# A change to a kernel

A Trainium2 kernel in raw Bass. Each change is traced through the code before it is run; then its result is given, and at the end why.

## The inputs

From the reference program:

~~~python
kernel_name = 'mk_decoder_postln_d1_seqx_r8_2cd312'
~~~

The reference program's inputs, by name, type and shape:

~~~text
x: float32 [16, 256, 128]
ctx_768: float32 [16, 64, 96]
mask_BxS_bk0: bool [16, 256]
L0_attn_Wq: float32 [128, 128]
L0_attn_bq: float32 [128]
L0_attn_Wk: float32 [128, 128]
L0_attn_bk: float32 [128]
L0_attn_Wv: float32 [128, 128]
L0_attn_bv: float32 [128]
L0_attn_gamma: float32 [128]
L0_attn_beta: float32 [128]
L0_xattn_Wq: float32 [128, 128]
L0_xattn_Wkv: float32 [256, 96]
L0_ffn_ln1_w: float32 [2, 128]
L0_ffn_ln1_b: float32 [2, 128]
L0_ffn_ln2_w: float32 [2, 128]
L0_ffn_ln2_b: float32 [2, 128]
L0_ffn_wq: float32 [2, 128, 128]
L0_ffn_wk: float32 [2, 128, 128]
L0_ffn_wv: float32 [2, 128, 128]
L0_ffn_wo: float32 [2, 128, 128]
L0_ffn_bq: float32 [2, 128]
L0_ffn_bk: float32 [2, 128]
L0_ffn_bv: float32 [2, 128]
L0_ffn_bo: float32 [2, 128]
L0_ffn_gate_w: float32 [2, 128, 8]
L0_ffn_gate_b: float32 [2, 8]
L0_ffn_e_w1: float32 [2, 8, 128, 512]
L0_ffn_e_b1: float32 [2, 8, 512]
L0_ffn_e_w2: float32 [2, 8, 512, 128]
L0_ffn_e_b2: float32 [2, 8, 128]
~~~

## The kernel

This version passes the check below. Parts that the changes do not touch are left out, as marked.

~~~python
from contextlib import ExitStack
import numpy as np
import concourse.bass as bass
from concourse import mybir
ALU = mybir.AluOpType
ACT = mybir.ActivationFunctionType
AX = mybir.AxisListType
F32 = mybir.dt.float32
F32R = mybir.dt.float32r
U8 = mybir.dt.uint8
U32 = mybir.dt.uint32
P = 128
B = 16
T = 256
NT = T // P
C = 128
# ... lines 17 to 34 left out
BIG = float(2 ** 32)
HIDE = -1.0e30
LANES = 3
RING = 12
class AT:
    gather = -37
    fetch = -29
    prepare = -23
# ... lines 43 to 45 left out
    split = -15
# ... lines 47 to 57 left out
class Unit:
    def __init__(self, kind, wq, wk, wv, wo=None, bq=None, bk=None, bk2=None, bv2=None, bo2=None, ln_w=None, ln_b=None):
        self.kind, self.n, self.attend, self.groups = kind, ROUNDS[kind], ATTEND[kind], PV_GROUPS[kind]
        self.outputs = self.attend + self.n + PV_LAG
# ... lines 62 to 65 left out
    def __init__(self, sem, units, per=1):
        self.sem, self.before, total = sem, [], 0
# ... lines 68 to 70 left out
    def at(self, g, n=1):
        return self.before[g] + n
# ... lines 73 to 78 left out
    def sem(self, g):
        return self.sems[g % len(self.sems)]
    def at(self, g):
        return self.value[g]
class Bank:
    def __init__(self, tensor):
        self.tensor, self.sem, self.value = tensor, None, 0
# ... lines 86 to 89 left out
        self.sem, self.value = sem, value
# ... lines 91 to 106 left out
def decoder(nc, ins, out):
    top = ExitStack()
    with top:
# ... lines 110 to 133 left out
        keeps = const("keeps", [P, B, NT])
        keybias = const("keybias", [P, B, NT])
# ... lines 136 to 146 left out
        resid = [const(f"resid{n}", [P, NT, C]) for n in range(LANES)]
# ... lines 148 to 152 left out
        AO = [const(f"ao{n}", [P, NT, C]) for n in range(2)]
        res = [const(f"res{n}", [P, NT, C]) for n in range(2)]
        normed = const("normed", [P, NT, C])
        offset = const("offset", [P, NT, C])
        aoT = const("aoT", [P, T])
        denom = const("denom", [P, NT, 8, 2])
        sums, gone = const("sums", [P, NT]), const("gone", [P, NT])
        keep2 = [const(f"keep2_{n}", [P, NT, 2]) for n in range(2)]
        norms = {n: [const(f"{what}_{n}", [P, NT] + more) for what, more in
                     (("stats", [6]), ("meanvar", [2]), ("vareps", []), ("rstd", []))] for n in ("pre", "post", "last", "route")}
# ... lines 163 to 169 left out
        for n in ("a_gamma", "a_beta"):
            w[n] = const(n, [P, C])
        for n in w:
            early.append((w[n][:], ins[n].to_broadcast([P, C]) if n in ("a_gamma", "a_beta") else ins[n]))
# ... lines 174 to 188 left out
        late += [(w["m0_gw"][:], ins["m0_gw"]), (w["m0_gb"][:], ins["m0_gb"].to_broadcast([P, E]))]
# ... lines 190 to 230 left out
        def ones_against_maxima(dve, n, heads=S4):
            for a in range(heads):
                i = dve.tensor_scalar(K[n][MROW:MREND, 4 * a:4 * a + 4, :],
                                      max_rows[MROW:MREND, 0:1, None].to_broadcast([MREND - MROW, S4, T]),
                                      max_rows[MROW:MREND, 1 + a:2 + a], None, ALU.mult)
            return i
        setup_ctx = ExitStack()
        with setup_ctx, nc.Block() as block:
# ... lines 239 to 287 left out
            def _(dve):
# ... lines 289 to 295 left out
                dve.tensor_reduce(max_rows[:, 1:1 + S4], max_row_part[:], AX.X, ALU.add).then_inc(sem_setup, 1)
# ... lines 297 to 324 left out
        for g, U in enumerate(units):
            at = first_slot[g - 1] + units[g - 1].n + (3 if units[g - 1].kind == "ctx" else 0) if g % (3 * B) else 0
            if g % (3 * B):
                last = units[g - 1]
                at = max(at, first_slot[g - 1] + last.attend + last.n - U.attend,
                         first_slot[g - 1] + last.outputs + OUTPUT_SLOTS[last.kind] - U.outputs - 2)
            if g % (3 * B) >= LANES:
                before = units[g - LANES]
                at = max(at, first_slot[g - LANES] + before.attend + before.n - 1 - AT.stack)
            first_slot.append(at)
        def signal(name, per=1):
            return Signal(semaphore(name), units, per)
        def transfers(name, lanes_of, per):
            return LaneSignal([semaphore(f"{name}{n}") for n in range(lanes_of)], units, per)
        fetched, resid_loaded, stored = transfers("fetched", LANES, 1), transfers("resid_loaded", LANES, 1), transfers("stored", 2, 1)
        windows_stored, stacked = transfers("windows_stored", 2, S4), transfers("stacked", LANES, S4 + 1)
        maxrows_placed = transfers("maxrows_placed", LANES, S4)
        tok_by_dve, tok_by_pool = signal("tok_by_dve", {"self": 1, "ffn": 1}), signal("tok_by_pool", {"ctx": 1})
        transposed, src_ready = signal("transposed"), signal("src_ready")
        projected, qk_taken = signal("projected"), signal("qk_taken")
        high_ready, split_ready, high_copied = signal("high_ready"), signal("split_ready"), signal("high_copied")
        values_projected, values_taken = signal("values_projected"), signal("values_taken")
        scores_ready, max_taken = signal("scores_ready", ROUNDS), signal("max_taken", ROUNDS)
        maxparts_ready, maxT_ready, maxrows_taken = signal("maxparts_ready"), signal("maxT_ready"), signal("maxrows_taken")
        st_ready, exp_done = signal("st_ready", ROUNDS), signal("exp_done", ROUNDS)
        masked = signal("masked", {"self": 12, "ffn": 12})
        pv_done = signal("pv_done", {kind: groups[-1] for kind, groups in PV_GROUPS.items()})
        o_taken, oT_ready, ao_ready = signal("o_taken"), signal("oT_ready"), signal("ao_ready")
        aoT_ready, aoT_taken, y_ready = (signal(n, {"ffn": 1}) for n in ("aoT_ready", "aoT_taken", "y_ready"))
        res_ready = signal("res_ready")
        norm_var = {"pre": signal("pre_var", {"ffn": 1}), "post": signal("post_var", {"self": 1}),
                    "last": signal("last_var", {"self": 1, "ctx": 1})}
        norm_rstd = {"pre": signal("pre_rstd", {"ffn": 1}), "post": signal("post_rstd", {"self": 1}),
                     "last": signal("last_rstd", {"self": 1, "ctx": 1})}
        norm_var["route"], norm_rstd["route"] = signal("route_var", {"ffn": 1}), signal("route_rstd", {"ffn": 1})
        def by_sequence(name, lanes_of=0, per=1):
            if lanes_of:
                return LaneSignal([semaphore(f"{name}{n}") for n in range(lanes_of)], [None] * B, per)
            return Signal(semaphore(name), [None] * B, per)
        routed_ready, route_transposed, route_src = (by_sequence(n) for n in ("routed_ready", "route_transposed", "route_src"))
        logits_ready, gap_ready, gate_ready = (by_sequence(n) for n in ("route_logits_ready", "route_gap_ready", "route_gate_ready"))
        mask_ready, ranks_ready, ranks_taken = (by_sequence(n) for n in ("route_mask_ready", "route_ranks_ready", "route_ranks_taken"))
        slots_ready, scattered = by_sequence("slots_ready"), by_sequence("scattered", 2, NT * K2)
        gathered_ready, combined = by_sequence("gathered_ready", LANES, NT * K2), by_sequence("combined")
        def parts_of(g):
            if units[g].kind != "ctx":
                return W[:]
            flat = W[:].rearrange("p w t -> p (w t)")[:, g % 2 * 1024:g % 2 * 1024 + WIN * (T + TC)]
            return flat.rearrange("p (w t) -> p w t", w=WIN)
        def tok_ready(g):
# ... lines 375 to 380 stand in the diff
        relaid = [stage * B + n for stage in (1, 2) for n in range(LANES)]
        keys_relaid = semaphore("keys_relaid")
        def ctx_keys(g):
            flat = K[g % LANES][:, 0:S4, :].rearrange("p h t -> p (h t)")
            return flat.rearrange("p (s a k) -> p s a k", s=S4, a=S4)
        def routes(g):
            return 2 * B <= g < 3 * B
        def step(instruction):
            dve_steps[0] += 1
            instruction.then_inc(dve_step, 1)
        def settle(dve):
            dve.wait_ge(dve_step, dve_steps[0])
        def source(g):
            seq, stage = g % B, g // B
            pair = (seq % 2, seq // 2)
            if stage == 0:
                return ins["x"][seq].rearrange("(n t) c -> t n c", t=P), None
            if stage == 1:
                return scratch_x1[seq], g - B
            if stage == 2:
                return scratch_x2[pair[0]][pair[1]], g - B
            return scratch_a[pair[0]][pair[1]], g - B
        def target(g):
            seq, stage = g % B, g // B
            if stage == 0:
                return scratch_x1[seq]
            return (scratch_x2 if stage == 1 else scratch_a)[seq % 2][seq // 2]
        def sp_fetch(sp, g):
            src, by = source(g)
            if g >= LANES:
                sp.wait_ge(*tok_ready(g - LANES))
            if g - LANES >= 3 * B:
                sp.wait_ge(combined_stored.sem(g % B - LANES), combined_stored.at(g % B - LANES))
            if by is not None:
                sp.wait_ge(stored.sem(by), stored.at(by))
            sp.dma_start(xin[g % LANES][:], src).then_inc(fetched.sem(g), 16)
            yield
        def sp_spread(sp, g):
            n = T + TC if units[g].kind == "ctx" else 2 * T
            sp.wait_ge(split_ready.sem, split_ready.at(g))
            sp.wait_ge(high_copied.sem, high_copied.at(g))
            if g >= 2:
                sp.wait_ge(stacked.sem(g - 2), stacked.at(g - 2))
            for a in range(S4):
                sp.dma_start(windows[g % 2][a].rearrange("w r t -> r w t")[:, :, 0:n],
# ... lines 426 to 447 left out
        def sp_resid(sp, g):
# ... lines 449 to 454 left out
            sp.dma_start(resid[g % LANES][:], src).then_inc(resid_loaded.sem(g), 16)
# ... lines 456 to 476 left out
        def sp_stages(g):
            U, at = units[g], first_slot[g]
            combined = ((AT.prepare, 2, sp_combined),) if g >= 3 * B else ()
            spread = () if U.kind == "ctx" else ((AT.spread, 1, sp_spread),)
            return combined + spread + ((AT.fetch - (6 if U.kind == "ctx" else 0), 2, sp_fetch), (AT.stack, 1, sp_stack),
                    (U.n + 2, 0, sp_maxrows), (U.attend + 2, 2, sp_resid), (U.outputs + OUTPUT_SLOTS[U.kind] + 1, 2, sp_store))
        def pe_transpose(pe, g):
            X, U = tokens, units[g]
# ... lines 485 to 488 left out
            if U.kind == "self":
                for t in range(NT):
                    i = pe.transpose(X[0:2, T + t * P:T + (t + 1) * P], keep2[g % 2][:, t, :], ident[:])
# ... lines 492 to 521 left out
        def pe_scores(pe, g):
            U, keys, queries = units[g], K[g % LANES], Q[g % LANES]
            pe.wait_ge(stacked.sem(g), stacked.at(g))
            for r in range(U.n):
# ... lines 526 to 534 left out
                else:
                    s, t, u = SCORE_ROUNDS[r]
                    if t == 0:
                        pe.matmul(bank[:], queries[0:MROW, s, 0:P], keys[0:MROW, s::S4, 0:P], start=True, stop=False)
                        i = pe.matmul(bank[:], ident_r[:], hide[:, None, :].to_broadcast([P, 4, P]),
                                      start=False, stop=True)
                    else:
                        pe.matmul(bank[:], queries[0:MROW, s, P:T], keys[0:MROW, 8 * u + s:8 * u + 8:S4, :],
                                  start=True, stop=False)
                        i = pe.matmul(bank[:].rearrange("p (h k) -> p h k", h=2)[:, :, P:T], ident_r[:],
                                      hide[:, None, :].to_broadcast([P, 2, P]), start=False, stop=True)
# ... lines 546 to 549 left out
        def pe_maxima(pe, g):
            bank = maxima_bank(g)
            X = bank.tensor
# ... lines 553 to 621 left out
        def pe_outputs(pe, g):
            X, U = mixed, units[g]
# ... lines 624 to 646 left out
        def pe_route(pe, g):
# ... lines 648 to 655 left out
            X = mixed
# ... lines 657 to 673 left out
        def pe_stages(g):
            U = units[g]
            route = ((U.outputs + 15, 3, pe_route),) if routes(g) else ()
            return route + ((AT.transpose, 3, pe_transpose), (AT.project, 3, pe_project), (AT.values_in[U.kind], 3, pe_values_in),
                    (0, 0, pe_scores), (U.n + 1, 2, pe_maxima), (U.attend, 1, pe_attend),
                    (U.attend + PV_LAG, 2, pe_values), (U.outputs + 1, 3, pe_outputs))
        def act_source(act, g):
            X, U = tokens, units[g]
# ... lines 682 to 702 left out
        def act_project(act, g):
            X, U = tokens, units[g]
# ... lines 705 to 741 left out
        def act_attend(act, g):
            U, seq = units[g], g % B
            for r in range(U.n):
# ... lines 745 to 749 left out
                if U.kind == "self":
                    bias["bias"] = keybias[:, seq, 0:1] if r % 6 < 4 else keybias[:, seq, 1:2]
# ... lines 752 to 777 left out
        def act_stages(g):
            U = units[g]
            route = ((U.outputs + 16, 1, act_route),) if routes(g) else ()
            spread = ((AT.spread + 1, 2, act_spread),) if U.kind == "ctx" else ()
            return route + spread + ((AT.transpose, 1, act_source), (AT.project, 1, act_project), (AT.values_in[U.kind], 1, act_values_in),
                    (U.n + 1, 1, act_maxima), (U.attend, 0, act_attend), (U.outputs - 1, 1, act_outputs))
        def norm_begin(dve, which, g, z, eps, weight=None):
# ... lines 785 to 787 left out
            step(i)
# ... lines 789 to 793 left out
            step(i)
            settle(dve)
            dve.tensor_scalar(vareps[:], meanvar[:, :, 1], eps, None, ALU.add).then_inc(norm_var[which].sem, 1)
            yield
            if weight is not None:
                for t in range(NT):
                    i = dve.scalar_tensor_tensor(normed[:, t, :], z[:, t, :], meanvar[:, t, 0:1], weight[:],
                                                 ALU.subtract, ALU.mult)
                step(i)
        def norm_end(dve, which, g, z, to):
            stats, meanvar, vareps, rstd = norms[which]
            dve.wait_ge(norm_rstd[which].sem, norm_rstd[which].at(g))
            for t in range(NT):
                i = dve.tensor_scalar(to[:, t, :], z[:, t, :], meanvar[:, t, 0:1], rstd[:, t:t + 1],
                                      ALU.subtract, ALU.mult)
            return i
        def dve_relay(dve, g):
            n = g % LANES
            if g >= LANES:
                dve.wait_ge(st_ready.sem, st_ready.at(g - LANES, units[g - LANES].n))
            step(dve.memset(K[n][0:MREND, 0:S4, :].bitcast(F32), 0.0))
            settle(dve)
            if units[g].kind == "ctx":
                for a in range(S4):
                    i = dve.tensor_scalar(ctx_keys(g)[MROW:MREND, :, a, :],
                                          max_rows[MROW:MREND, 0:1, None].to_broadcast([MREND - MROW, S4, TC]),
                                          max_rows[MROW:MREND, 1 + a:2 + a], None, ALU.mult)
            else:
                i = ones_against_maxima(dve, n, 1)
            i.then_inc(keys_relaid, 1)
            yield
        def dve_prepare(dve, g):
            U, x, seq = units[g], xin[g % LANES], g % B
            if U.kind == "ctx":
                return
            dve.wait_ge(fetched.sem(g), fetched.at(g))
            if g >= 3 * B:
                dve.wait_ge(gathered_ready.sem(seq), gathered_ready.at(seq))
                for k in range(K2):
                    for t in range(NT):
                        i = dve.scalar_tensor_tensor(x[:, t, :], gathered[g % LANES][:, t, k, :], gates[:, seq, t, k:k + 1],
                                                     x[:, t, :], ALU.mult, ALU.add)
                    if k == 0:
                        step(i)
                        settle(dve)
                i.then_inc(combined.sem, 1)
                yield
                dve.wait_ge(combined.sem, combined.at(seq))
            if U.kind == "ffn":
                yield from norm_begin(dve, "pre", g, x, 1e-5)
            if U.kind == "self":
                step(dve.tensor_reduce(sums[:], x[:], AX.X, ALU.add))
                settle(dve)
                step(dve.tensor_scalar(gone[:], sums[:], 0.0, None, ALU.is_equal))
                settle(dve)
                if g >= 2:
                    dve.wait_ge(transposed.sem, transposed.at(g - 2))
                dve.tensor_scalar(keybias[:, seq], gone[:], -BIG, None, ALU.mult)
                dve.tensor_scalar(keep2[g % 2][:], gone[:, :, None].to_broadcast([P, NT, 2]), -1.0, 1.0, ALU.mult, ALU.add)
                step(dve.tensor_scalar(keeps[:, seq], gone[:], -1.0, 1.0, ALU.mult, ALU.add))
            yield from rest(1 if U.kind == "ffn" else 2)
            if g >= 2:
                dve.wait_ge(transposed.sem, transposed.at(g - 2))
            if U.kind == "ffn":
                i = norm_end(dve, "pre", g, x, tok[g % 2])
            else:
                settle(dve)
                for t in range(NT):
                    i = dve.tensor_scalar(tok[g % 2][:, t, :], x[:, t, :], keeps[:, seq, t:t + 1], None, ALU.mult)
            i.then_inc(tok_by_dve.sem, 1)
            yield
        def dve_split(dve, g):
            U = units[g]
            dve.wait_ge(qk_taken.sem, qk_taken.at(g))
            alone = U.kind != "ctx" or units[g - 1].kind != "ctx"
            if g and alone:
                dve.wait_ge(windows_stored.sem(g - 1), windows_stored.at(g - 1))
            if g >= 2 and not (alone and U.kind == units[g - 1].kind):
                dve.wait_ge(windows_stored.sem(g - 2), windows_stored.at(g - 2))
            flat = W[:].rearrange("p w t -> p (w t)")
            W3 = parts_of(g)
            n = T + TC if U.kind == "ctx" else 2 * T
            dve.tensor_copy(W3[:, 0, 0:n], QK[:, 0:n]).then_inc(high_ready.sem, 1)
            yield
            dve.wait_ge(high_ready.sem, high_ready.at(g))
            if U.kind == "ctx":
                dve.tensor_tensor(W3[:, 1, 0:T], QK[:, 0:T], W3[:, 0, 0:T].bitcast(F32), ALU.subtract)
                i = dve.tensor_tensor(W3[:, 2, T:n], QK[:, T:n], W3[:, 0, T:n].bitcast(F32), ALU.subtract)
            else:
                low = flat[:, 2 * T:].rearrange("p (x y) -> p x y", x=2)[:, :, 0:T]
                i = dve.tensor_tensor(low, QK[:].rearrange("p (x t) -> p x t", x=2),
                                      W[:, 0].bitcast(F32).rearrange("p (x t) -> p x t", x=2), ALU.subtract)
            i.then_inc(split_ready.sem, 1)
            yield
        def dve_scores(dve, g):
            U, most = units[g], negmax[g % 2]
            for r in range(U.n):
                n = scores_ready.at(g, r)
                dve.wait_ge(scores_ready.sem, n + 1)
                bank = score_banks[n % 3]
                if U.kind == "ctx":
                    t, s = r // 2, 2 * (r % 2)
                    i = dve.tensor_reduce(most[:, t, s:s + 2, :], bank[:].rearrange("p (s a k) -> p s a k", s=2, a=S4),
                                          AX.X, ALU.max, negate=True)
                else:
                    s, t, u = SCORE_ROUNDS[r]
                    heads = slice(0, 4) if t == 0 else slice(2 * u, 2 * u + 2)
                    i = dve.tensor_reduce(most[:, t, s, heads], bank[:].rearrange("p (a k) -> p a k", k=P * (t + 1)),
                                          AX.X, ALU.max, negate=True)
                i.then_inc(max_taken.sem, 1)
                yield
            dve.wait_ge(max_taken.sem, max_taken.at(g, U.n))
            if g >= 2:
                dve.wait_ge(maxT_ready.sem, maxT_ready.at(g - 2))
            parts = maxparts[g % 2][:, :, 0:8 * S4].rearrange("p t (s h a) -> p t s h a", s=S4, h=2)
            high, low = parts[:, :, :, 0, :], parts[:, :, :, 1, :]
            step(dve.tensor_copy(high, most[:]))
            settle(dve)
            dve.tensor_tensor(low, most[:], high.bitcast(F32), ALU.subtract).then_inc(maxparts_ready.sem, 1)
            yield
        def dve_outputs(dve, g):
            U, X, ao, to, seq = units[g], mixed, AO[g % 2], res[g % 2], g % B
            dve.wait_ge(oT_ready.sem, oT_ready.at(g))
            o = X[:].rearrange("p (t x b r) -> p t x b r", t=NT, x=8, b=2)
            if U.kind == "self":
                step(dve.tensor_scalar(denom[:], o[:, :, :, :, DH], 1e-30, None, ALU.max))
                settle(dve)
                step(dve.reciprocal(denom[:], denom[:]))
            else:
                step(dve.reciprocal(denom[:], o[:, :, :, :, DH]))
            if g >= 2 and units[g - 2].kind == "ffn":
                dve.wait_ge(aoT_ready.sem, aoT_ready.at(g - 2))
            denom_done = dve_steps[0]
            yield
            dve.wait_ge(dve_step, denom_done)
            for t in range(NT):
                if U.kind == "ctx":
                    i = dve.tensor_tensor(ao[:, t].rearrange("p (h d) -> p h d", d=DH),
                                          X[:, t * T:(t + 1) * T].rearrange("p (h r) -> p h r", r=16)[:, :, 0:DH],
                                          denom[:, t].rearrange("p x b -> p (x b)")[:, :, None].to_broadcast([P, H, DH]),
                                          ALU.mult)
                else:
                    i = dve.tensor_tensor(ao[:, t].rearrange("p (b x d) -> p b x d", b=2, d=DH),
                                          o[:, t, :, :, 0:DH].rearrange("p x b d -> p b x d"),
                                          denom[:, t].rearrange("p x b -> p b x")[:, :, :, None].to_broadcast([P, 2, 8, DH]),
                                          ALU.mult)
            i.then_inc(ao_ready.sem, 1)
            yield
            dve.wait_ge(resid_loaded.sem(g), resid_loaded.at(g))
            if g:
                dve.wait_ge(res_ready.sem, res_ready.at(g - 1))
            if g >= 2:
                dve.wait_ge(stored.sem(g - 2), stored.at(g - 2))
            if routes(g - 2):
                dve.wait_ge(routed_ready.sem, routed_ready.at((g - 2) % B))
            if U.kind == "self":
                dve.wait_ge(ao_ready.sem, ao_ready.at(g))
# ... lines 951 to 957 stand in the diff
                dve.wait_ge(dve_step, added)
                yield from norm_begin(dve, "post", g, to, 1e-8, weight=w["a_gamma"])
# ... lines 960 to 965 stand in the diff
                                                 offset[:, t, :], ALU.mult, ALU.add)
                step(i)
            if U.kind == "ctx":
                dve.wait_ge(ao_ready.sem, ao_ready.at(g))
                step(dve.tensor_tensor(normed[:], ao[:], resid[g % LANES][:], ALU.add))
            if U.kind != "ffn":
                summed = dve_steps[0]
                yield
                dve.wait_ge(dve_step, summed)
                yield from norm_begin(dve, "last", g, normed, 1e-5)
                yield
                norm_end(dve, "last", g, normed, to).then_inc(res_ready.sem, 1)
            else:
                yield from rest(2)
                dve.wait_ge(y_ready.sem, y_ready.at(g))
                dve.tensor_tensor(to[:], resid[g % LANES][:], X[:, 0:NT * C].rearrange("p (t c) -> p t c", t=NT),
                                  ALU.add).then_inc(res_ready.sem, 1)
            yield
        def dve_route(dve, g):
            X, q = mixed, g % B
            hot, mask = route_hot, route_mask[q % 2]
            dve.wait_ge(res_ready.sem, res_ready.at(g))
            if q:
                dve.wait_ge(routed_ready.sem, routed_ready.at(q - 1))
            yield from norm_begin(dve, "route", g, res[g % 2], 1e-5)
            yield from rest(12)
            dve.wait_ge(logits_ready.sem, logits_ready.at(q))
            step(dve.tensor_tensor(route_logits[:], X[:, 0:NT * E].rearrange("p (t e) -> p t e", t=NT),
                                   w["m0_gb"][:, None, :].to_broadcast([P, NT, E]), ALU.add))
            settle(dve)
            for t in range(NT):
                i = dve.max(route_top[:, t, :], route_logits[:, t, :])
            step(i)
            settle(dve)
            if q:
                dve.wait_ge(gate_ready.sem, gate_ready.at(q - 1))
            dve.tensor_tensor(route_diff[:], route_top[:, :, 0], route_top[:, :, 1], ALU.subtract).then_inc(gap_ready.sem, 1)
            for t in range(NT):
                i = dve.max_index(route_index[:, t, :], route_top[:, t, :], route_logits[:, t, :])
            step(i)
            settle(dve)
            step(dve.tensor_copy(chosen_e[:, q], route_index[:, :, 0:K2]))
            settle(dve)
            step(dve.tensor_tensor(hot[:], number[:, None, None, :].to_broadcast([P, NT, K2, E]),
                                   chosen_e[:, q][:, :, :, None].to_broadcast([P, NT, K2, E]), ALU.is_equal))
            settle(dve)
            dve.tensor_tensor(mask[:], hot[:, :, 0], hot[:, :, 1], ALU.add).then_inc(mask_ready.sem, 1)
            yield from rest(3)
            dve.wait_ge(ranks_ready.sem, ranks_ready.at(q))
            step(dve.tensor_tensor(route_rank[:], X[:, 0:NT * E].rearrange("p (t e) -> p t e", t=NT),
                                   taken[:, None, :].to_broadcast([P, NT, E]), ALU.add))
            settle(dve)
            dve.tensor_tensor(taken[:], taken[:], X[:, NT * E:(NT + 1) * E], ALU.add).then_inc(ranks_taken.sem, 1)
            step(dve.tensor_tensor(route_places[:], hot[:], route_rank[:, :, None, :].to_broadcast([P, NT, K2, E]), ALU.mult))
            settle(dve)
            step(dve.tensor_reduce(slot[:, q], route_places[:], AX.X, ALU.add))
            settle(dve)
            if q >= 2:
                dve.wait_ge(scattered.sem(q - 2), scattered.at(q - 2))
            dve.tensor_copy(slot_index[q % 2][:], slot[:, q]).then_inc(slots_ready.sem, 1)
            yield
        def dve_stages(g):
            U = units[g]
            relay = ((AT.stack, 0, dve_relay),) if g in relaid else ()
            if routes(g):
                relay += ((U.outputs + 6, 2, dve_route),)
            return relay + ((AT.prepare - (1 if g >= 3 * B else 0), 2, dve_prepare), (AT.split, 1, dve_split), (0, 0, dve_scores),
                    (U.outputs + 1, 2, dve_outputs))
        def pool_attend(pool, g):
            U = units[g]
            for r in range(U.n):
                n = st_ready.at(g, r)
                pool.wait_ge(exp_done.sem, n + 1)
                heads, width = (2, T) if r % 6 < 4 else (4, P)
                block = probs[:, n % RING].rearrange("p (h q) -> p h q", h=heads)[:, :, 0:P]
                pool.affine_select(out=block, in_=block, compare_op=ALU.is_ge, fill=0.0, base=0,
                                   pattern=[[0, heads], [1, P]], channel_multiplier=-1).then_inc(masked.sem, 1)
                yield
        def pool_prepare(pool, g):
            x, seq = xin[g % LANES], g % B
            pool.wait_ge(fetched.sem(g), fetched.at(g))
            if g >= 2:
                pool.wait_ge(transposed.sem, transposed.at(g - 2))
# ... lines 1049 to 1054 stand in the diff
            pool.wait_ge(high_ready.sem, high_ready.at(g))
            W3 = parts_of(g)
            pool.tensor_copy(W3[:, 1, T:n], W3[:, 0, T:n].bitcast(F32))
            pool.tensor_copy(W3[:, 2, 0:T], W3[:, 0, 0:T].bitcast(F32)).then_inc(high_copied.sem, 1)
            yield
        def pool_norm(pool, which, g):
            stats, meanvar, vareps, rstd = norms[which]
            pool.wait_ge(norm_var[which].sem, norm_var[which].at(g))
            pool.tensor_tensor(rstd[:], vareps[:], minus_half[:], ALU.pow).then_inc(norm_rstd[which].sem, 1)
            yield
        def pool_pre(pool, g):
            yield from pool_norm(pool, "pre", g)
        def pool_post(pool, g):
            yield from pool_norm(pool, "post", g)
        def pool_last(pool, g):
            yield from pool_norm(pool, "last", g)
        def pool_route(pool, g):
            q, (stats, meanvar, vareps, rstd) = g % B, norms["route"]
            yield from pool_norm(pool, "route", g)
            pool.wait_ge(norm_rstd["route"].sem, norm_rstd["route"].at(g))
            if q >= 2:
                pool.wait_ge(scattered.sem(q - 2), scattered.at(q - 2))
                pool.wait_ge(route_transposed.sem, route_transposed.at(q - 2))
            for t in range(NT):
                i = pool.tensor_scalar(routed[q % 2][:, t, :], res[g % 2][:, t, :], meanvar[:, t, 0:1], rstd[:, t:t + 1],
                                       ALU.subtract, ALU.mult)
            i.then_inc(routed_ready.sem, 1)
            yield from rest(17)
            pool.wait_ge(slots_ready.sem, slots_ready.at(q))
            if q == 0:
                pool.wait_ge(sem_rows_cleared, 16 * (E * B * T // 512 + 1))
            for t in range(NT):
                for k in range(K2):
                    pool.indirect_dma_start(routed_rows[:, :], bass.IndirectOffsetOnAxis(ap=slot_index[q % 2][:, t, k:k + 1], axis=0),
                                            routed[q % 2][:, t, :], None).then_inc(scattered.sem(q), 16)
                    yield
        def pool_gather(pool, g):
            q = g % B
            if q >= LANES:
                pool.wait_ge(combined.sem, combined.at(q - LANES))
            for t in range(NT):
                for k in range(K2):
                    pool.indirect_dma_start(gathered[g % LANES][:, t, k, :], None, expert_rows[:, :],
                                            bass.IndirectOffsetOnAxis(ap=y_index[:, q, t, k:k + 1], axis=0)).then_inc(gathered_ready.sem(q), 16)
                    yield
        def pool_stages(g):
            U = units[g]
            side = ()
            if routes(g):
                side = ((U.outputs + 7, 1, pool_route),)
            if g >= 3 * B:
                side = ((AT.gather, 1, pool_gather),)
            if U.kind == "ctx":
# ... lines 1108 to 1114 stand in the diff
                interleave([(first_slot[g] + at, rank, stage(eng, g)) for g in items for at, rank, stage in stages(g)] + list(more))
            with nc.Block() as block:
                @block.sync
                def _(sp):
                    emit(sp, sp_stages, [(0, 3, stage(sp)) for stage in extra])
                    for g in items[-2:]:
                        sp.wait_ge(stored.sem(g), stored.at(g))
                    sp.wait_ge(sem_late_dma, 16 * len(late))
                @block.tensor
                def _(pe):
                    emit(pe, pe_stages)
                @block.scalar
                def _(act):
                    emit(act, act_stages)
                @block.vector
                def _(dve):
                    emit(dve, dve_stages)
                @block.gpsimd
                def _(pool):
                    emit(pool, pool_stages)
        tokens_bank, mixed_bank = Bank(tokens), Bank(mixed)
        attention(range(3 * B), extra=[sp_late, sp_clear])
        def token_experts():
            WEIGHTS = 6
            hidden_banks, y_banks, token_banks = banks[0:3], banks[3:5], banks[5:7]
            lnw, lnb = w["m0_lnw"], w["m0_lnb"]
            one = [None] * TILES
            def signal(name, per=1):
                return Signal(semaphore("tile_" + name), one, per)
            def transfers(name, lanes_of, per=1):
                return LaneSignal([semaphore(f"tile_{name}{n}") for n in range(lanes_of)], one, per)
            rows_loaded, weights_loaded, stored = transfers("rows_loaded", LANES), transfers("weights_loaded", WEIGHTS, 4), transfers("stored", LANES)
            transposed, src_ready = signal("transposed"), signal("src_ready")
            hidden_ready, gelu_done, y_ready, y_taken = signal("hidden_ready", 2), signal("gelu_done", 2), signal("y_ready"), signal("y_taken")
            table_step, table_ready = semaphore("table_step"), semaphore("table_ready")
            flat = probs[:].rearrange("p r n -> p (r n)")
            hidden_of = [flat[:, n * FC * T:(n + 1) * FC * T].rearrange("p (c t) -> p c t", c=FC) for n in range(LANES)]
            y_of = [flat[:, LANES * FC * T + n * NT * C:LANES * FC * T + (n + 1) * NT * C] for n in range(LANES)]
            hidden_w = [hidden_room[:, n * FF:(n + 1) * FF] for n in range(WEIGHTS)]
            out_w = [out_room[:, n * FF:(n + 1) * FF].rearrange("p (c n) -> p c n", c=FC) for n in range(WEIGHTS)]
            out_b = [hidden_room[:, WEIGHTS * FF + n * C:WEIGHTS * FF + (n + 1) * C] for n in range(WEIGHTS)]
            hidden_b = [out_room[:, WEIGHTS * FF + n * FC:WEIGHTS * FF + (n + 1) * FC] for n in range(WEIGHTS)]
            biases_out = ins["rows"][:, M0_B2:M0_B2 + E * C].rearrange("o (e c) -> (o e) c", e=E)
            blocks = routed_rows.rearrange("(b p n) c -> b p (n c)", p=P, n=NT)
            results = expert_rows.rearrange("(b p n) c -> b p (n c)", p=P, n=NT)
            flat = flat[:, LANES * (FC * T + NT * C):]
# ... lines 1161 to 1178 left out
            def sp_weights(sp, j):
# ... lines 1180 to 1186 left out
                sp.dma_start(out_b[lane], biases_out[bass.ds(e, 1)].to_broadcast([P, C])).then_inc(weights_loaded.sem(j), 16)
# ... lines 1188 to 1245 left out
            def dve_out(dve, j):
# ... lines 1247 to 1249 left out
                dve.tensor_tensor(y_of[j % LANES].rearrange("p (t c) -> p t c", t=NT),
                                  y_banks[j % 2][:, 0:NT * C].rearrange("p (t c) -> p t c", t=NT),
                                  out_b[j % WEIGHTS][:, None, :].to_broadcast([P, NT, C]), ALU.add).then_inc(y_taken.sem, 1)
                yield
            def dve_table(dve):
# ... lines 1255 to 1261 left out
                done(dve.tensor_tensor(over, counts[:, :, None].to_broadcast([P, E, B]),
                                       multiples[:, None, :].to_broadcast([P, E, B]), ALU.is_gt))
                done(dve.tensor_reduce(tiles, over, AX.X, ALU.add))
                done(dve.tensor_tensor(ends_parts, tiles[:, None, :].to_broadcast([P, E, E]), upto[:], ALU.mult))
                done(dve.tensor_reduce(ends, ends_parts, AX.X, ALU.add))
                done(dve.tensor_tensor(past, tile_number[0:1, :, None].to_broadcast([1, TILES, E]),
                                       ends[0:1, None, :].to_broadcast([1, TILES, E]), ALU.is_ge))
                done(dve.tensor_reduce(which, past, AX.X, ALU.add))
                done(dve.tensor_scalar(which, which, float(E - 1), None, ALU.min))
                done(dve.tensor_copy(tile_expert[:], which))
                done(dve.tensor_scalar(short, tiles, -1.0, float(B), ALU.mult, ALU.add))
                done(dve.tensor_tensor(past, past, short[0:1, None, :].to_broadcast([1, TILES, E]), ALU.mult))
                done(dve.tensor_reduce(skipped, past, AX.X, ALU.add))
                done(dve.tensor_tensor(skipped, skipped, tile_number[0:1], ALU.add))
# ... lines 1276 to 1278 left out
                done(dve.scalar_tensor_tensor(shift, shift, float(T), region[:], ALU.mult, ALU.subtract))
                e_of, s_of = (x[:].rearrange("p b t k -> p (b t k)") for x in (chosen_e, slot))
                done(dve.tensor_tensor(moved, number[:, None, :].to_broadcast([P, pairs, E]),
                                       e_of[:, :, None].to_broadcast([P, pairs, E]), ALU.is_equal))
                done(dve.tensor_tensor(moved, moved, shift[:, None, :].to_broadcast([P, pairs, E]), ALU.mult))
                done(dve.tensor_reduce(shifted, moved, AX.X, ALU.add))
                done(dve.tensor_tensor(y_index[:].rearrange("p b t k -> p (b t k)"), shifted, s_of, ALU.add))
                done(dve.tensor_scalar(gates[:, :, :, 0], route_tanh[:], 0.5, 0.5, ALU.mult, ALU.add))
                done(dve.tensor_scalar(gates[:, :, :, 1], route_tanh[:], -0.5, 0.5, ALU.mult, ALU.add))
# ... lines 1288 to 1310 left out
        def sequence_experts():
# ... lines 1312 to 1314 left out
            def signal(name, per=1):
                return Signal(semaphore("expert_" + name), one, per)
# ... lines 1317 to 1320 left out
            tok_ready, transposed, src_ready, logits_ready = (signal(n) for n in ("tok_ready", "transposed", "src_ready", "logits_ready"))
            diff_ready, chosen, halves_ready, weights_ready, spread_ready, cw_ready = (
                signal(n) for n in ("diff_ready", "chosen", "halves_ready", "weights_ready", "spread_ready", "cw_ready"))
            hidden_ready, gelu_done, y_ready = (signal(n, 2 * K2) for n in ("hidden_ready", "gelu_done", "y_ready"))
            base_ready, y_taken, res_ready = signal("base_ready"), signal("y_taken", K2), signal("res_ready")
            first_var, first_rstd, last_var, last_rstd = (signal(n) for n in ("first_var", "first_rstd", "last_var", "last_rstd"))
# ... lines 1327 to 1334 left out
            x_kept, x2_kept, base = resid, [K[n][:, 0:1, :].bitcast(F32).rearrange("p h (n c) -> p (h n) c", n=NT) for n in range(LANES)], base_sum
# ... lines 1336 to 1347 left out
            def sp_weights(sp, q):
# ... lines 1349 to 1353 left out
                for k in range(K2):
# ... lines 1355 to 1359 left out
                    sp.dma_start(out_b[lane][:, k], ins["m1_b2"][bass.ds(e, 1)].to_broadcast([P, C])).then_inc(weights_loaded.sem(q), 16)
# ... lines 1361 to 1434 left out
            def norm_stats(dve, which, z):
# ... lines 1436 to 1438 left out
                step(i)
            def norm_var_of(dve, which, since, done):
# ... lines 1441 to 1444 left out
                step(i)
                settle(dve)
                dve.tensor_scalar(vareps[:], meanvar[:, :, 1], 1e-5, None, ALU.add).then_inc(done.sem, 1)
            def norm_apply(dve, which, z, to):
                stats, meanvar, vareps, rstd = norms[which]
                for t in range(NT):
                    i = dve.tensor_scalar(to[:, t, :], z[:, t, :], meanvar[:, t, 0:1], rstd[:, t:t + 1],
                                          ALU.subtract, ALU.mult)
                return i
            def dve_gate(dve, q):
# ... lines 1455 to 1471 left out
                step(dve.scalar_tensor_tensor(logits[lane][:], gate_bank[0:1, 0:E], 1.0 / T, gb[:], ALU.mult, ALU.add))
                settle(dve)
                step(dve.max(top[lane][:], logits[lane][:]))
                settle(dve)
# ... lines 1476 to 1481 left out
                dve.tensor_scalar(halves[two][:, 0:1], tanh[two][:], 0.5, 0.5, ALU.mult, ALU.add)
                dve.tensor_scalar(halves[two][:, 1:2], tanh[two][:], -0.5, 0.5, ALU.mult, ALU.add).then_inc(halves_ready.sem, 1)
# ... lines 1484 to 1490 left out
            def dve_out(dve, q):
# ... lines 1492 to 1495 left out
                for e in range(K2):
                    dve.wait_ge(y_ready.sem, y_ready.at(q, 2 * e + 2))
                    i = dve.scalar_tensor_tensor(total, y_banks[e][:, 0:NT * C], cw2[lane][:, e:e + 1], total, ALU.mult, ALU.add)
# ... lines 1499 to 1501 left out
                norm_stats(dve, "last", base[two])
                since = dve_steps[0]
                yield
                norm_var_of(dve, "last", since, last_var)
# ... lines 1506 to 1509 left out
                norm_apply(dve, "last", base[two], res[two]).then_inc(res_ready.sem, 1)
# ... lines 1511 to 1518 left out
            def pool_last(pool, q):
                pool_rstd(pool, "last", last_var, last_rstd, q)
                yield
            def pool_base(pool, q):
# ... lines 1523 to 1528 left out
                pool.tensor_tensor(base[two][:], x_kept[lane][:], x2_kept[lane], ALU.add).then_inc(pool_step, 1)
                for e in range(K2):
                    pool.tensor_scalar(out_b[lane][:, e], out_b[lane][:, e], cw2[lane][:, e:e + 1], None, ALU.mult).then_inc(pool_step, 1)
                for e in range(K2):
                    pool.wait_ge(pool_step, 4 * q + 3 + e)
                    i = pool.tensor_tensor(base[two][:], base[two][:], out_b[lane][:, e, None, :].to_broadcast([P, NT, C]), ALU.add)
# ... lines 1535 to 1559 left out
def _layout(i):
# ... lines 1561 to 1567 left out
    d["a_beta"] = i["L0_attn_beta"].reshape(1, C)
# ... lines 1569 to 1600 left out
~~~

## The check

Each version is built for the chip and then run in the instruction-level simulator with its race detector on. The run must end, and the outputs must be finite and agree with the reference within bounds. A version can fail by a data race, a semaphore race, a deadlock, NaN or inf, wrong values, a read of memory that it has not written, or a refusal by the build. The simulator fills memory that was never written with NaN and refuses most reads of bytes that still belong to an earlier tile.

## Change 1, to the kernel above

~~~diff
--- before.py
+++ after.py
@@ -375,6 +375,7 @@
             made = tok_by_pool if units[g].kind == "ctx" else tok_by_dve
             return made.sem, made.at(g)
         combined_stored = by_sequence("combined_stored", 2)
+        gone_ready, masks_ready, offset_ready = (signal(n, {"self": 1}) for n in ("gone_ready", "masks_ready", "offset_ready"))
         dve_step = semaphore("dve_step")
         dve_steps = [0]
         round_read = [pv_done.at(g, n) for g, U in enumerate(units) for n in U.groups]
@@ -951,7 +952,6 @@
                 for t in range(NT):
                     i = dve.scalar_tensor_tensor(to[:, t, :], ao[:, t, :], keeps[:, seq, t:t + 1], resid[g % LANES][:, t, :],
                                                  ALU.mult, ALU.add)
-                dve.tensor_tensor(offset[:], resid[g % LANES][:], w["a_beta"][:, None, :].to_broadcast([P, NT, C]), ALU.add)
                 step(i)
                 added = dve_steps[0]
                 yield
@@ -960,6 +960,7 @@
                 centred = dve_steps[0]
                 yield
                 dve.wait_ge(norm_rstd["post"].sem, norm_rstd["post"].at(g))
+                dve.wait_ge(offset_ready.sem, offset_ready.at(g))
                 dve.wait_ge(dve_step, centred)
                 for t in range(NT):
                     i = dve.scalar_tensor_tensor(normed[:, t, :], normed[:, t, :], norms["post"][3][:, t:t + 1],
@@ -1049,6 +1050,22 @@
             for t in range(NT):
                 i = pool.tensor_scalar(tok[g % 2][:, t, :], x[:, t, :], pads[:, seq, t:t + 1], None, ALU.mult)
             i.then_inc(tok_by_pool.sem, 1)
+            yield
+        def pool_masks(pool, g):
+            seq = g % B
+            pool.wait_ge(gone_ready.sem, gone_ready.at(g))
+            if g >= 2:
+                pool.wait_ge(transposed.sem, transposed.at(g - 2))
+            pool.tensor_scalar(keybias[:, seq], gone[:], -BIG, None, ALU.mult)
+            pool.tensor_scalar(keep2[g % 2][:], gone[:, :, None].to_broadcast([P, NT, 2]), -1.0, 1.0, ALU.mult, ALU.add)
+            pool.tensor_scalar(keeps[:, seq], gone[:], -1.0, 1.0, ALU.mult, ALU.add).then_inc(masks_ready.sem, 1)
+            yield
+        def pool_offset(pool, g):
+            pool.wait_ge(resid_loaded.sem(g), resid_loaded.at(g))
+            if g:
+                pool.wait_ge(norm_var["last"].sem, norm_var["last"].at(g - 1))
+            pool.tensor_tensor(offset[:], resid[g % LANES][:], w["a_beta"][:, None, :].to_broadcast([P, NT, C]),
+                               ALU.add).then_inc(offset_ready.sem, 1)
             yield
         def pool_copy_high(pool, g):
             n = T + TC if units[g].kind == "ctx" else 2 * T
@@ -1108,7 +1125,8 @@
                 return ((AT.normalise - 6, 1, pool_prepare), (AT.split, 1, pool_copy_high), (U.outputs + 5, 1, pool_last))
             if U.kind == "ffn":
                 return side + ((AT.prepare + 1, 1, pool_pre), (AT.split, 1, pool_copy_high), (U.attend, 0, pool_attend))
-            return ((AT.split, 1, pool_copy_high), (U.attend, 0, pool_attend), (U.outputs + 5, 1, pool_post),
+            return ((AT.prepare + 1, 1, pool_masks), (AT.split, 1, pool_copy_high), (U.attend, 0, pool_attend),
+                    (U.outputs + 3, 1, pool_offset), (U.outputs + 5, 1, pool_post),
                     (U.outputs + 9, 1, pool_last))
         def attention(items, extra=()):
             def emit(eng, stages, more=()):
~~~

### Trace

1. The hunks, in the diff's order.
   - Hunk 375: creates `gone_ready, masks_ready, offset_ready`, three `Signal`s with a count of one per "self" unit, so three semaphores more.
   - Hunk 951: deletes the DVE `tensor_tensor` that wrote `offset` from `resid` and `a_beta`.
   - Hunk 960: DVE gains `dve.wait_ge(offset_ready.sem, offset_ready.at(g))` before `offset` is read.
   - Hunk 1049: adds `pool_masks` (reads `gone`; writes `keybias`, `keep2`, `keeps`; raises `masks_ready`) and `pool_offset` (reads `resid`, `a_beta`; writes `offset`; raises `offset_ready`).
   - Hunk 1108: puts `pool_masks` at `AT.prepare + 1` and `pool_offset` at `U.outputs + 3` in the Pool list of "self" units.

2. The hunk headers, to be sure that no changed line lies outside them. 375 goes to 375 with one line added, so the next offset is +1, and 951 goes to 952. That hunk loses one line, so the offset is 0 and 960 goes to 960. One line is added there, so 1049 goes to 1050. Sixteen lines are added there, so the offset is 17 and 1108 goes to 1125. All the headers agree. Nothing between 381 and 950 is altered, and `dve_prepare` and `pe_transpose` therefore stand as printed before the change.

3. Hunk 375, who raises `gone_ready`? The name is new, so no line of the version before can mention it, left-out lines included. In the changed text it occurs twice: in its creation and in `pool.wait_ge(gone_ready.sem, gone_ready.at(g))`. The natural producer would be the DVE line `step(dve.tensor_scalar(gone[:], sums[:], 0.0, None, ALU.is_equal))`. `step` attaches `then_inc(dve_step, 1)`, so that instruction raises `dve_step` and not `gone_ready`. The count of `gone_ready` is 0 for the whole run.

4. What value does the wait ask for? `at(g, n=1)` returns `self.before[g] + n`. For the first "self" unit `before` is 0, whatever other kinds stand in front of it, since only "self" is counted. The wait is for 1. The last "self" unit would ask for as many as there are such units. Could a wait for 1 pass with a semaphore at 0? `wait_ge` needs the value to be at least 1, so it cannot.

5. Does a "self" unit exist and reach this stage? `pool_stages` falls through to the last `return` when the kind is neither "ctx" nor "ffn". `attention(range(3 * B), ...)` emits all 48 units, and `dve_prepare` and `dve_outputs` have "self" branches for kinds in that range. The table `units` is left out. `source(g)` gives stage 0 from `ins["x"]`, and the post-norm with `a_gamma` needs a "self" kind, so at least one exists. Its first Pool stage becomes `(AT.prepare + 1, 1, pool_masks)` at slot -22 (`prepare = -23`), ahead of `pool_copy_high` at `AT.split`, -15. Without "self" units the hunk would be dead code, which the `norm_var["post"]` signal, counted only for "self", speaks against.

6. What stops behind that wait? Pool runs its stream in its own order, with its own program counter, so every Pool instruction after the wait is held. For the first "self" unit:
   - `pool_copy_high` does not run, so `high_copied` is not raised.
   - `sp_spread` waits `sp.wait_ge(high_copied.sem, high_copied.at(g))` and SP stops.
   - `stacked` for that unit is not completed from there, and `pe_scores` begins with `pe.wait_ge(stacked.sem(g), stacked.at(g))`.
   - `pool_attend` does not raise `masked`, and `pool_post` does not raise `post_rstd`.

   No other engine can release Pool, since no instruction anywhere increments `gone_ready`. This is independent of scheduling.

7. Hunks 951 and 960. The deletion removes the only printed writer of `offset` on DVE; the new writer is `pool_offset`, later on the same blocked Pool stream. `offset_ready` would be raised by it, so DVE would stop there as well, if it got that far. The read is guarded by the wait, so no unwritten `offset` is read. `step(i)` now follows the `scalar_tensor_tensor` loop directly, with `i` from that loop, so `added` still counts a real instruction.

8. `pool_offset` on its own merits. Its operands `resid`, `a_beta` and `offset` are SBUF tensors; Pool cannot touch PSUM, and it does not here. The reader of the previous unit's `offset` is the DVE `scalar_tensor_tensor`, before the "last" norm of that unit. `norm_var["last"].at(g - 1)` is raised by a DVE instruction that comes after a settled chain on `normed`. That orders the rewrite after the earlier reads.

9. `pool_masks` on its own merits. `dve_prepare` still writes `keybias`, `keep2` and `keeps` for "self" units, so two engines would write the same bytes. `masks_ready` is waited on by nobody: `dve_prepare` relies on `settle(dve)` before it reads `keeps`. If the Pool writes ran, they would have no order against the DVE writes, and that would be a data race. A rewrite of `gone` for the next unit would not be held by the Pool reads either. But those Pool instructions lie behind the wait of step 3 and are never issued, so the race is not met.

10. Could a refusal by the build come first? `tensor_scalar` with two immediates on Pool is a form already in use in the kernel on Pool with per-partition scalars, and the broadcast input is the DVE one. Three more semaphores against the 256 on the core, of which some are reserved, cannot be totalled, as the other allocations are partly left out.

11. Weighing. The wait on `gone_ready` for 1 against a count of 0 is certain on every schedule, at Pool's first stage for the first "self" unit. The unordered double write of the masks is latent behind it. The forecast is a hang: Pool stops, SP and PE follow, and the run cannot end.

Verdict before the run: it deadlocks (chance of passing: 2 in 100).

### Result

The version deadlocked.

~~~text
DeadlockException: Deadlock detected!
simulate(): machine quiescent with 60 timeline(s) still parked — deadlock:
  core 0 I-13194: parked on SemWait { wait: SyncWait { sync_type: semaphore, id: 175, ant_name: Some("gone_ready"), wait_mode: sem_ge_imm, wait_value: Some(1), wait_reg: None }, receive_overhead_ns: 35 }
  core 0 I-1417: parked on SemWait { wait: SyncWait { sync_type: semaphore, id: 116, ant_name: Some("stacked0"), wait_mode: sem_ge_imm, wait_value: Some(80), wait_reg: None }, receive_overhead_ns: 29 }
[cut]
~~~

## Trying a fix

Step 3 found it: I-13194 waits for 1 on `gone_ready`, id 175, which nothing raises; `stacked0` at 80 belongs to I-1417, and the message is cut. DVE must raise `gone_ready` at `is_equal`. Step 9's latent race needs the DVE mask writes removed and `masks_ready` awaited.

~~~diff
--- before.py
+++ after.py
@@ -846,11 +846,5 @@
                 step(dve.tensor_reduce(sums[:], x[:], AX.X, ALU.add))
                 settle(dve)
-                step(dve.tensor_scalar(gone[:], sums[:], 0.0, None, ALU.is_equal))
-                settle(dve)
-                if g >= 2:
-                    dve.wait_ge(transposed.sem, transposed.at(g - 2))
-                dve.tensor_scalar(keybias[:, seq], gone[:], -BIG, None, ALU.mult)
-                dve.tensor_scalar(keep2[g % 2][:], gone[:, :, None].to_broadcast([P, NT, 2]), -1.0, 1.0, ALU.mult, ALU.add)
-                step(dve.tensor_scalar(keeps[:, seq], gone[:], -1.0, 1.0, ALU.mult, ALU.add))
+                dve.tensor_scalar(gone[:], sums[:], 0.0, None, ALU.is_equal).then_inc(gone_ready.sem, 1)
             yield from rest(1 if U.kind == "ffn" else 2)
             if g >= 2:
@@ -859,5 +853,5 @@
                 i = norm_end(dve, "pre", g, x, tok[g % 2])
             else:
-                settle(dve)
+                dve.wait_ge(masks_ready.sem, masks_ready.at(g))
                 for t in range(NT):
                     i = dve.tensor_scalar(tok[g % 2][:, t, :], x[:, t, :], keeps[:, seq, t:t + 1], None, ALU.mult)
~~~

Each "self" unit now raises `gone_ready` once and awaits `masks_ready` before `keeps` is read, so the next write of `gone` follows Pool's reads. `tok_by_dve` comes after that wait and carries the order to readers of `keep2` and `keybias`. Pool's mask stage is one slot after the producer, and DVE's wait likely one slot later. The left-out waits before the `resid` reload and the Pool form of `tensor_scalar` are the remaining risk; a pass is likely. Chance of passing: 85 in 100.

The patched version passed the check.

The run confirms that both Pool stages build and that the mask handshake and the offset handshake end without a race; the patched version was not run on a chip. The patch cures the fault and keeps the whole change, with no order beyond the handshake. No run tested its two hunks apart. That DVE's wait precedes the next write of `gone` rests partly on the left-out `rest`. No other printed place needs the same repair.

## Why change 1 failed

The deciding rule comes from the code and the message: a `wait_ge` for 1 or more whose semaphore nothing raises is not met. A chip would hang too, since the debugging page of the Trainium skill lists unsatisfiable semaphore waits as a cause of hangs. Before the change DVE wrote `gone`, the masks and `tok` itself, ordered by `dve_step` and `settle(dve)`, so no signal to Pool was needed.

The trace in hindsight. Steps 3 and 4 decided it, and step 6 followed the chain to `stacked`. Step 10 is false in calling two immediates on Pool "a form already in use in the kernel on Pool": the printed Pool `tensor_scalar` lines take per-partition pointers such as `pads[:, seq, t:t + 1]`. The patched version, which keeps `pool_masks`, settles that the build accepts it. Step 5 rested partly on the left-out `units` table, and the message settles that such a unit exists. The double write and the unheld rewrite of `gone` in step 9 were not run. The patched version has neither: it drops the DVE writes, and its wait on `masks_ready` before `tok` is written also stands ahead of the next unit's write of `gone`, as the race detector bears out.

To carry over. When work moves to another engine behind a new semaphore, find the instruction that raises it, and check that the old engine's own copy of the work is gone or ordered against the new one, and that the new results and the reuse of the inputs are ordered, here by the wait on the return semaphore `masks_ready`.
